# A change to a kernel

A Trainium2 kernel in raw Bass. Each change is traced through the code before it is run; then its result is given, and at the end why.

## The inputs

From the reference program:

~~~python
kernel_name = 'mk_adaln_d1_jaxref_r4_f7cf9a'
~~~

The reference program's inputs, by name, type and shape:

~~~text
L0_attn_x: float32 [4, 1024, 512]
L0_attn_ln1_g: float32 [512]
L0_attn_ln1_b: float32 [512]
L0_attn_ln2_g: float32 [512]
L0_attn_ln2_b: float32 [512]
L0_attn_tm_w: float32 [512]
L0_attn_tm_u: float32 [512]
L0_attn_tm_mu_r: float32 [512]
L0_attn_tm_mu_k: float32 [512]
L0_attn_tm_mu_v: float32 [512]
L0_attn_tm_Wr: float32 [512, 512]
L0_attn_tm_Wk: float32 [512, 512]
L0_attn_tm_Wv: float32 [512, 512]
L0_attn_tm_Wout: float32 [512, 512]
L0_attn_cm_mu_r: float32 [512]
L0_attn_cm_mu_k: float32 [512]
L0_attn_cm_Wr: float32 [512, 512]
L0_attn_cm_Wk: float32 [512, 512]
L0_attn_cm_Wv: float32 [512, 512]
L0_ffn_Wr: float32 [8, 512]
L0_ffn_Wg: float32 [8, 352, 512]
L0_ffn_Wu: float32 [8, 352, 512]
L0_ffn_Wd: float32 [8, 512, 352]
L0_ffn_Wsg: float32 [704, 512]
L0_ffn_Wsu: float32 [704, 512]
L0_ffn_Wsd: float32 [512, 704]
L0_c: float32 [4, 512]
L0_wmod: float32 [512, 3072]
~~~

## The kernel

This version passes the check below. Parts that the changes do not touch are left out, as marked.

~~~python
import math
from contextlib import ExitStack
import concourse.bass as bass
from concourse import mybir
ALU = mybir.AluOpType
ACT = mybir.ActivationFunctionType
AX = mybir.AxisListType
F32 = mybir.dt.float32
F32R = mybir.dt.float32r
I32 = mybir.dt.int32
P = 128
D = 512
# ... lines 13 to 15 left out
NT = N // P
# ... lines 17 to 19 left out
F = 352
FK = -(-F // P)
GU = 2 * F
RAW = C * GU + FK * D
# ... lines 24 to 30 left out
LAG = 4
STEPS = 2 * FU + LAG
# ... lines 33 to 37 left out
GROUPS = [(0, 8), (8, 8), (16, 8), (24, 4), (28, 4)]
GT = max(size for _, size in GROUPS)
# ... lines 40 to 45 stand in the diff
        self.sem = sem
        self.at = {name: i + 1 for i, name in enumerate(names)}
    def done(self, n, name):
        return self.sem, n * len(self.at) + self.at[name]
class Apart:
    def __init__(self, sem, prefix, *names):
        self.sem_of = {name: sem(f"{prefix}_{name}") for name in names}
    def done(self, n, name):
        return self.sem_of[name], n + 1
class Tile:
    def __init__(self, pair, offset, count, first=0):
        self.pair, self.offset, self.count, self.first = pair, offset, count, first
        self.p = offset % 2
        self.n = offset if pair is None else 2 * pair + offset
        self.half = offset // 2 if pair is None else pair + offset // 2
    def back(self, d):
        return Tile(self.pair, self.offset - d, self.count, self.first)
    def real(self):
        return self.pair is not None or self.first <= self.offset < self.count
    def pairs_since(self, first):
        return Tile(self.pair, self.offset - first, NT // 2)
    def only(self, n):
        return self.pair is None and self.n == n
# ... lines 69 to 166 left out
def joined(lead, lag, time_step, channel_step):
    done = -lead
    for n in range(JOIN, NT + lag):
        time_step(Tile(None, n, NT))
        for s in range(done, CHANNEL_UP_TO[n]):
            channel_step(Tile(None, s, NT))
        done = max(done, CHANNEL_UP_TO[n])
    for s in range(done, STEPS + 1):
        channel_step(Tile(None, s, NT))
# ... lines 176 to 188 left out
def in_turn(*stages):
    def body(t):
        for stage_of, lag in stages:
            s = t.back(lag)
            if s.real():
# ... lines 194 to 199 stand in the diff
    def scratch(name, shape, dt=F32):
        return nc.dram_tensor(name, shape, dt).ap()
# ... lines 202 to 210 left out
    with ctx:
        def sem(name):
            return ctx.enter_context(nc.semaphore(name))
# ... lines 214 to 217 left out
        def flat(ap):
            return ap.rearrange("p a b -> p (a b)")
        psum = [ctx.enter_context(nc.psum_tensor(f"bank{i}", [P, D], F32)) for i in range(8)]
# ... lines 221 to 251 left out
        hi, lo = {}, {}
# ... lines 253 to 296 left out
        second = Shelf(nc, w1_at)
        gu_hi, gu_lo, dn_hi, dn_lo = [], [], [], []
        gu_in, dn_in = [], []
# ... lines 300 to 316 left out
        second.at = max(second.at, w1_at + 8 * 4 * C * D + 4 * (2 * D + D + 8 * D))
        h2T = second.put("h2T", [P, 2, C, P + 1])
        xm2_hi = second.put("xm2_hi", [P, 2, C, P], F32R)
        xm2_lo = second.put("xm2_lo", [P, 2, C, P], F32R)
        rs_t = second.put("rs_t", [P, D])
        sr2 = second.put("sr2", [P, 2, D])
        k2_t = second.put("k2_t", [P, D])
        k2_hi = second.put("k2_hi", [P, C, P], F32R)
        k2_lo = second.put("k2_lo", [P, C, P], F32R)
# ... lines 326 to 339 left out
        routing = Shelf(nc, route_at)
# ... lines 341 to 349 left out
        earlier = routing.put("earlier", [P, P], F32R)
# ... lines 351 to 415 left out
        sw_in = [sem(f"sw_in{i}") for i in range(4)]
# ... lines 417 to 455 left out
        rkv_pe = steps("rkv_pe", "r", "k", "v")
# ... lines 457 to 460 left out
        rw_pe = steps("rw_pe", "turned", "out")
        rw_act = steps("rw_act", "rw_hi")
        rw_vec = steps("rw_vec", "rw_lo")
# ... lines 464 to 472 left out
        rk2_pe = steps("rk2_pe", "r2", "k2")
        post2_act = steps("post2_act", "sr2", "relu", "k2")
# ... lines 475 to 477 left out
        y_vec = steps("y_vec", "y")
# ... lines 479 to 493 left out
        dn_pad = sem("dn_pad")
# ... lines 495 to 519 left out
        def product(pe, acc, act_hi, act_lo, w_hi, w_lo):
            chunks = len(act_hi)
            for i in range(chunks):
                pe.matmul(acc, act_hi[i], w_hi[i], start=(i == 0), stop=False)
                pe.matmul(acc, act_hi[i], w_lo[i], start=False, stop=False)
                last = pe.matmul(acc, act_lo[i], w_hi[i], start=False, stop=(i == chunks - 1))
            return last
        def chunks_of(ap, n=C):
            return [ap[:, c, :] for c in range(n)]
# ... lines 529 to 532 left out
        def bank_chunks(bank):
            return bank[:].rearrange("p (c t) -> p c t", c=C)
# ... lines 535 to 541 stand in the diff
            batch = t.n // TPB
            return mod_t_in[batch % 2], 16 * (batch // 2) + 16
# ... lines 544 to 556 left out
        def load_raw_dn(sp, i, dn_rows):
            whole = FK - 1
            sp.dma_start(raw[i][:, C * GU:C * GU + whole * D].rearrange("p (k d) -> p k d", k=whole),
                         dn_rows[0:whole * P, :].rearrange("(k p) d -> p k d", p=P)).then_inc(raw_dn_in[i], 16)
            sp.dma_start(raw[i][0:F - whole * P, C * GU + whole * D:RAW],
                         dn_rows[whole * P:F, :]).then_inc(raw_dn_in[i], 16)
# ... lines 563 to 573 left out
        def _(sp):
            names = ["ln1_g", "ln1_b", "ln2_g", "ln2_b", "mu_r", "mu_k", "mu_v", "mu_r2", "mu_k2"]
            def load_wmod(q):
                for c in range(C):
                    sp.dma_start(wmod[:, c, 2 * q * D:2 * (q + 1) * D],
                                 io["wmod"][c * P:(c + 1) * P, 2 * q * D:2 * (q + 1) * D]).then_inc(wmod_in[q], 16)
            def load_weight(i):
                if 2 <= i < NW - 1:
                    sp.wait_ge(wsplit_lo, i - 1)
                sp.dma_start(staged[i].rearrange("p (c n) -> p c n", c=C),
                             io["w_" + ORDER[i]].rearrange("(c p) n -> p c n", p=P)).then_inc(staged_in[i][0], 16)
# ... lines 585 to 587 left out
            sp.dma_start(cT[:], io["cT"].rearrange("(c p) b -> p c b", p=P)).then_inc(c_in, 16)
# ... lines 589 to 600 left out
            for b in range(B):
                sp.dma_start(flat(mod1[:, b]), mod_d[b, 0:2 * D].partition_broadcast(P)).then_inc(mod1_in, 16)
# ... lines 603 to 608 left out
            sp.dma_start(u_bc[:], io["u"].partition_broadcast(P)).then_inc(u_in, 16)
            sp.dma_start(wrt[:], io["wrT"].rearrange("(c p) e -> p c e", p=P)).then_inc(vec_in, 16)
# ... lines 611 to 631 left out
            def load_hin(t):
                row = sp.snap(t.n * P) if t.pair is not None else t.n * P
# ... lines 634 to 637 left out
            def store_x2(t):
                row = sp.snap(t.n * P) if t.pair is not None else t.n * P
                sp.wait_ge(*x2_vec.done(t.n, "x2"))
                sp.dma_start(x2_d[bass.ds(row, P), :], hin_t[:, t.p, :]).then_inc(x2_out[t.p], 16)
            def load_x2(t):
                row = sp.snap(t.n * P) if t.pair is not None else t.n * P
# ... lines 644 to 647 left out
            def first_x2(t):
                if t.only(JOIN - 1):
# ... lines 650 to 660 stand in the diff
                             io["sh_dn"][i][0:whole * P, :].rearrange("(k p) d -> p k d", p=P)).then_inc(sw_in[2 + i], 16)
                sp.dma_start(dn_in[i][0:F - whole * P, whole, :],
                             io["sh_dn"][i][whole * P:F, :]).then_inc(sw_in[2 + i], 16)
# ... lines 664 to 673 stand in the diff
                    load_gb(0)
                if t.pair is None and t.n == 2 * TPB + LAG + 1:
                    sp.wait_ge(*base_vec.done(TPB - 1, "gated"))
                    load_gb(1)
            def later_x2(t):
                if t.pair is not None or t.n >= 2:
# ... lines 680 to 688 left out
            def load_x2r(t):
                row = t.n * P
                if t.back(2).real():
                    sp.wait_ge(*res_vec.done(t.back(2).n, "x3"))
# ... lines 693 to 700 left out
            def store_xres(t):
                row = t.n * P
                sp.wait_ge(*res_vec.done(t.n, "xres"))
                sp.dma_start(xres_d[row:row + P, :], xr_t[:, t.p, :]).then_inc(xres_out[t.p], 16)
            def store_h3(t):
# ... lines 706 to 715 left out
            def store_rs(v):
# ... lines 717 to 729 left out
                sp.dma_start(sc_rows[:, n % 2, :], h3_d[n * P:(n + 1) * P, :]).then_inc(sc_in[n % 2], 16)
            def load_next_scattered(t):
# ... lines 732 to 745 stand in the diff
            for n in range(24, 26):
                load_scattered(n)
# ... lines 748 to 758 left out
            def load_gu(j):
                if j >= 2:
                    sp.wait_ge(*rw_lo_vec.done(j - 2, "gu_lo"))
                if j >= NJ:
                    load_raw_gu(sp, j % 2, io["sh_gu"][j - NJ])
# ... lines 764 to 839 left out
        def _(pool):
# ... lines 841 to 867 left out
            def rw(t):
                pool.wait_ge(*sr_act.done(t.n, "sr"))
                pool.wait_ge(*post_vec.done(t.n, "vk"))
                if t.back(1).real():
                    pool.wait_ge(*rw_pe.done(t.back(1).n, "turned"))
                pool.tensor_tensor(rw_t, vk_t, sr_t[t.p], ALU.mult).then_inc(rw_pool.sem, 1)
            time_lead, time_lag, time_step = in_turn((diff, -1), (x_rstd, -4), (rw, 1), (h_rstd, -3))
            time_mix(pool, time_lead, time_lag, time_step)
            def rstd_2(t):
# ... lines 877 to 882 left out
            def diff_2(t):
                pool.wait_ge(*h2T_act.done(t.n, "h2T"))
                pool.wait_ge(*mix2_vec.done(t.n, "first_col"))
                pool.tensor_tensor(diff2[:], h2T[:, t.p, :, 1:P + 1], h2T[:, t.p, :, 0:P],
                                   ALU.subtract).then_inc(mix2_pool.sem, 1)
            def rstd_3(t):
                pool.wait_ge(*ln3_vec.done(t.n, "moments"))
                if t.back(1).real():
                    pool.wait_ge(*ln3_pool.done(t.back(1).n, "rstd"))
                pool.tensor_tensor(var2[:, 1:2], mv3[:, t.p, 1:2], eps[:], ALU.add).then_inc(ln3_pool.sem, 1)
                pool.wait_ge(*ln3_pool.done(t.n, "var"))
                pool.tensor_tensor(rstd3[:, t.p, :], var2[:, 1:2], minus_half[:], ALU.pow).then_inc(ln3_pool.sem, 1)
# ... lines 895 to 902 left out
                    scatter(n)
            def route_consts(t):
# ... lines 905 to 910 stand in the diff
                pool.wait_ge(route_const_i, 3)
                pool.tensor_copy(route["iota"][:], iota_i[:]).then_inc(route_const, 1)
                pool.tensor_copy(region[:, 0, :], region_i[:]).then_inc(route_const, 1)
# ... lines 914 to 921 stand in the diff
                    pool.wait_ge(*t1_pe.done(NT - 1, "turned"))
# ... lines 923 to 929 stand in the diff
                      channel_multiplier=0).then_inc(table_const_i, 1)
            pool.iota(first_row_i[:, NPAIR:NJ, :], [[P, NSINGLE], [0, E]], base=0,
# ... lines 932 to 947 left out
            for pair in range(NT // 2):
                for k, (rows, arrived) in enumerate(((cb_y1, y1_in), (cb_y2, y2_in))):
                    if pair >= 2:
                        pool.wait_ge(*(cb_vec.done(pair - 2, "both") if k else cb_act.done(pair - 2, "first")))
                    for a in range(2):
                        n = 2 * pair + a
                        pool.indirect_dma_start(rows[:, pair % 2, a, :], None, ys_d,
                                                bass.IndirectOffsetOnAxis(ap=out_slots[:, k, n:n + 1], axis=0)
                                                ).then_inc(arrived[pair % 2], 16)
        @block.scalar
        def _(act):
            act.wait_ge(c_in, 16)
            act.activation(cT[:], cT[:], ACT.Silu).then_inc(silu_c, 1)
            for i, w in enumerate(ORDER):
# ... lines 962 to 964 left out
                act.activation(flat(hi[w][:]), staged[i], ACT.Copy).then_inc(wsplit_hi, 1)
# ... lines 966 to 975 left out
            def mix_hi(t):
                if t.back(2).real():
                    act.wait_ge(*rkv_pe.done(t.back(2).n, "v"))
# ... lines 979 to 981 left out
            def sr(t):
                if t.back(2).real():
                    act.wait_ge(*rw_pool.done(t.back(2).n, "rw"))
                act.wait_ge(*rkv_pe.done(t.n, "r"))
# ... lines 986 to 989 left out
            def rwhi(t):
                if t.back(1).real():
                    act.wait_ge(*rw_pe.done(t.back(1).n, "out"))
                act.wait_ge(*rw_pe.done(t.n, "turned"))
                act.activation(flat(rw_hi[:]), PS_TR[:], ACT.Copy).then_inc(rw_act.sem, 1)
            time_lead, time_lag, time_step = in_turn((sk, 1), (sr, 0), (rwhi, 2), (mix_hi, -1), (h1T_of, -2))
            time_mix(act, time_lead, time_lag, time_step)
            def h2T_of(t):
# ... lines 998 to 1004 left out
            def mix2_hi(t):
                if t.back(1).real():
                    act.wait_ge(*rk2_pe.done(t.back(1).n, "k2"))
                act.wait_ge(*mix2_vec.done(t.n, "mixed"))
                act.activation(xm2_hi[:].rearrange("p m c t -> p (m c t)"), mix2[:].rearrange("p m c t -> p (m c t)"),
                               ACT.Copy).then_inc(mix2_act.sem, 1)
            def sr2_of(t):
                if t.back(2).real():
                    act.wait_ge(*res_vec.done(t.back(2).n, "xres"))
                act.wait_ge(*rk2_pe.done(t.n, "r2"))
                act.activation(sr2[:, t.p, :], PS_R2[:], ACT.Sigmoid).then_inc(post2_act.sem, 1)
            def k2_of(t):
                if t.back(1).real():
                    act.wait_ge(*tk_pe.done(t.back(1).n, "turned"))
                act.wait_ge(*rk2_pe.done(t.n, "k2"))
                act.activation(k2_t[:], PS_K2[:], ACT.Relu).then_inc(post2_act.sem, 1)
                act.wait_ge(*post2_act.done(t.n, "relu"))
                act.activation(k2_t[:], k2_t[:], ACT.Square).then_inc(post2_act.sem, 1)
            def k2hi(t):
                if t.back(1).real():
                    act.wait_ge(*tk_pe.done(t.back(1).n, "cv"))
                act.wait_ge(*tk_pe.done(t.n, "turned"))
                act.activation(flat(k2_hi[:]), PS_TK[:], ACT.Copy).then_inc(tk_act.sem, 1)
            def h3hi(t):
# ... lines 1029 to 1032 left out
                act.activation(flat(h3_hl[:, 0]), PS_T23[:], ACT.Copy).then_inc(t3_act.sem, 1)
            def store_turned(t):
                row = t.n * P
                act.wait_ge(*t3_vec.done(t.n, "h3_lo"))
# ... lines 1037 to 1044 stand in the diff
                    i = t.n - 3
                    act.wait_ge(dn_pad, 2)
                    act.wait_ge(sw_in[2 + i], 32)
                    act.activation(flat(dn_hi[i][:]), flat(dn_in[i][:]), ACT.Copy).then_inc(sh_split_hi, 1)
            def hidhi(u, follows=True):
# ... lines 1050 to 1052 left out
                act.activation(flat(hid_hi[:]), PS_H[:, 0:FK * P], ACT.Copy).then_inc(u_act.sem, 1)
            def silu(u, bank, follows=True):
# ... lines 1055 to 1057 left out
                act.activation(sg_t[:], PS_G[bank][:, 0:F], ACT.Silu).then_inc(u_act.sem, 1)
# ... lines 1059 to 1065 left out
            def first_turned(t):
# ... lines 1067 to 1069 left out
            def hidhi_of(v):
                if in_fused(v) and v.back(1).real():
                    hidhi(v.back(1).n, v.back(2).real())
            def silu_of(v):
# ... lines 1074 to 1086 left out
            def route_ones_of(t):
# ... lines 1088 to 1091 left out
            def route_exp_of(g):
                if g is not None:
# ... lines 1094 to 1108 stand in the diff
                else:
                    act.wait_ge(*u_pe.done(max(u for u in UNIT if UNIT[u].early and UNIT[u].x_slot == k), "up"))
                act.wait_ge(*x_pe.done(k, "turned"))
                act.activation(flat(ex_x_hi[k % 2]), PS_X[:], ACT.Copy).then_inc(x_act.sem, 1)
            def expert_hi(j, part):
                if part == "gu":
                    act.wait_ge(*u_pe.done(LAST_OF[j - 2], "up"))
                    act.wait_ge(raw_gu_in[j % 2], 16 * (j // 2) + 16)
                    act.activation(flat(gu_hi[j % 2][:]), raw[j % 2][:, 0:C * GU], ACT.Copy).then_inc(rw_hi_act.sem, 1)
                else:
                    act.wait_ge(*u_pe.done(LAST_OF[j - 2], "down"))
                    act.wait_ge(raw_dn_in[j % 2], 32 * (j // 2) + 32)
                    act.activation(flat(dn_hi[j % 2][:]), raw[j % 2][:, C * GU:RAW], ACT.Copy).then_inc(rw_hi_act.sem, 1)
# ... lines 1122 to 1184 left out
        def _(dve):
# ... lines 1186 to 1287 left out
            def z_of(t):
# ... lines 1289 to 1292 left out
            def vk_of(t):
# ... lines 1294 to 1298 left out
            def rwlo(t):
# ... lines 1300 to 1302 left out
            def x2_of(t):
                dve.wait_ge(*rw_pe.done(t.n, "out"))
                dve.wait_ge(hin_in[t.p], 16 * t.half + 16)
                dve.tensor_tensor(hin_t[:, t.p, :], PS_O[:], hin_t[:, t.p, :], ALU.add).then_inc(x2_vec.sem, 1)
            time_lead, time_lag, time_step = in_turn(
# ... lines 1308 to 1311 left out
            def stats_2(t):
                dve.wait_ge(x2_in[t.p], 16 * t.half + 16)
                dve.bn_stats(st2[:, t.p, :], x2_t[:, t.p, :]).then_inc(ln2_vec.sem, 1)
            def moments_2(t):
                bridge(dve, 2, ln2_vec.done(t.n, "stats"))
                dve.bn_aggr(mv2[:, t.p, :], st2[:, t.p, :]).then_inc(ln2_vec.sem, 1)
            def xhat_2(t):
# ... lines 1319 to 1321 left out
                dve.tensor_scalar(xh2[:], x2_t[:, t.p, :], mv2[:, t.p, 0:1], rstd2[:, t.p, :], ALU.subtract,
                                  ALU.mult).then_inc(xh2_vec.sem, 1)
            def first_col_2(t):
                if t.back(1).real():
                    dve.wait_ge(*h2T_act.done(t.back(1).n, "h2T"))
                dve.tensor_tensor(h2T[:, t.p, :, 0:1], h2T[:, 1 - t.p, :, P:P + 1],
                                  keep[:, bass.ds(t.n * C, C)].unsqueeze(2), ALU.mult).then_inc(mix2_vec.sem, 1)
            def mixes_2(t):
                if t.back(1).real():
                    dve.wait_ge(*mix2_act.done(t.back(1).n, "mix_hi"))
                dve.wait_ge(*mix2_pool.done(t.n, "diff"))
                for m, mu in enumerate((MUR2, MUK2)):
                    for c in range(C):
                        last = dve.scalar_tensor_tensor(mix2[:, m, c, :], diff2[:, c, :], vecs[:, mu, c:c + 1],
                                                        h2T[:, t.p, c, 0:P], ALU.mult, ALU.add)
                last.then_inc(mix2_vec.sem, 1)
            def mix_lo_2(t):
                dve.wait_ge(*mix2_act.done(t.n, "mix_hi"))
                dve.tensor_tensor(xm2_lo[:].rearrange("p m c t -> p (m c t)"),
                                  mix2[:].rearrange("p m c t -> p (m c t)"),
                                  xm2_hi[:].rearrange("p m c t -> p (m c t)").bitcast(F32),
                                  ALU.subtract).then_inc(mix2_vec.sem, 1)
            def k2lo(t):
                dve.wait_ge(*tk_act.done(t.n, "k2_hi"))
                dve.tensor_tensor(flat(k2_lo[:]), PS_TK[:], flat(k2_hi[:]).bitcast(F32),
                                  ALU.subtract).then_inc(tk_vec.sem, 1)
# ... lines 1348 to 1354 stand in the diff
                dve.tensor_tensor(sr2[:, t.p, :], sr2[:, t.p, :], x2r_t[:, t.p, :], ALU.add).then_inc(res_vec.sem, 1)
            def gated(t):
                dve.wait_ge(*mod_t_ready(t))
                dve.wait_ge(*res_vec.done(t.n, "x3"))
                dve.tensor_tensor(sr2[:, t.p, :], sr2[:, t.p, :], mod_t[:, t.n // TPB % 2, 0, :], ALU.mult).then_inc(res_vec.sem, 1)
            def xres(t):
                dve.wait_ge(xr_in[t.p], 16 * t.half + 16)
                dve.wait_ge(*res_vec.done(t.n, "gated"))
                dve.tensor_tensor(xr_t[:, t.p, :], xr_t[:, t.p, :], sr2[:, t.p, :], ALU.add).then_inc(res_vec.sem, 1)
            def stats_3(t):
                dve.wait_ge(*res_vec.done(t.n, "xres"))
                dve.bn_stats(st3[:, t.p, :], xr_t[:, t.p, :]).then_inc(ln3_vec.sem, 1)
            def moments_3(t):
                bridge(dve, 3, ln3_vec.done(t.n, "stats"))
                dve.bn_aggr(mv3[:, t.p, :], st3[:, t.p, :]).then_inc(ln3_vec.sem, 1)
            def scaled_3(t):
# ... lines 1371 to 1375 left out
                dve.scalar_tensor_tensor(h3_t[:, t.p, :], xr_t[:, t.p, :], mv3[:, t.p, 0:1], mod_t[:, t.n // TPB % 2, 2, :],
                                         ALU.subtract, ALU.mult).then_inc(ln3_vec.sem, 1)
            def h3_of(t):
                dve.wait_ge(*ln3_pool.done(t.n, "rstd"))
                dve.wait_ge(*ln3_vec.done(t.n, "scaled"))
                dve.scalar_tensor_tensor(h3_t[:, t.p, :], h3_t[:, t.p, :], rstd3[:, t.p, :], mod_t[:, t.n // TPB % 2, 1, :],
                                         ALU.mult, ALU.add).then_inc(ln3_vec.sem, 1)
            def h3lo(t):
                dve.wait_ge(*t3_act.done(t.n, "h3_hi"))
                dve.tensor_tensor(flat(h3_hl[:, 1]), PS_T23[:], flat(h3_hl[:, 0]).bitcast(F32),
                                  ALU.subtract).then_inc(t3_vec.sem, 1)
            def logits_out(t):
                dve.wait_ge(*t3_pe.done(t.n, "logits"))
                dve.tensor_scalar(lg_part[:, t.p, :], PS_LG[:, 0:8], 1.0, None, ALU.mult).then_inc(lg_vec.sem, 1)
                dve.wait_ge(*lg_vec.done(t.n, "part"))
# ... lines 1391 to 1408 stand in the diff
                if t.pair is None and 4 <= t.n <= 5:
                    i = t.n - 4
                    dve.wait_ge(sh_split_hi, i + 3)
                    dve.tensor_tensor(flat(dn_lo[i][:]), flat(dn_in[i][:]), flat(dn_hi[i][:]).bitcast(F32),
                                      ALU.subtract).then_inc(sh_split_lo, 1)
            def hid_rows(u, half, bank):
                dve.wait_ge(*u_act.done(u, "silu"))
                dve.wait_ge(*u_pe.done(u, "up"))
                dve.tensor_tensor(hid[:, half, 0:F], PS_U[bank][:, 0:F], sg_t[:], ALU.mult).then_inc(u_vec.sem_of["hid"], 1)
            def hidlo_rows(u):
                dve.wait_ge(*u_act.done(u, "hid_hi"))
                dve.tensor_tensor(flat(hid_lo[:]), PS_H[:, 0:FK * P], flat(hid_hi[:]).bitcast(F32),
                                  ALU.subtract).then_inc(u_vec.sem_of["hid_lo"], 1)
            def fused_hid(v):
# ... lines 1423 to 1426 left out
            def fused_hidlo(v):
                if in_fused(v) and v.back(1).real():
                    hidlo_rows(v.back(1).n)
            def base_fused(tile, last_unit, follows):
# ... lines 1431 to 1434 left out
                dve.tensor_tensor(gated_t[:], PS_Y[:], gb_t[:], ALU.mult).then_inc(base_vec.sem, 1)
                dve.wait_ge(rs_in, 16 * tile + 16)
                dve.wait_ge(*base_vec.done(tile, "gated"))
                dve.tensor_tensor(rs_t[:], rs_t[:], gated_t[:], ALU.add).then_inc(base_vec.sem, 1)
            def fused_base(v):
# ... lines 1440 to 1446 left out
            def less_max(g):
# ... lines 1448 to 1461 left out
            def softmax_and_first(g):
# ... lines 1463 to 1477 left out
            def row_slots(g):
# ... lines 1479 to 1484 left out
                for k, name in enumerate(("oh1", "oh2")):
                    link(dve.tensor_tensor(tmp, route[name][:, 0:size, :], pos, ALU.mult))
# ... lines 1487 to 1489 left out
            def routing(wait, piece):
                def at(t):
                    g = group_at(t.n, wait)
                    if g is not None:
                        piece(g)
                return at
            def hot_pad(t):
# ... lines 1497 to 1516 stand in the diff
                link(dve.tensor_tensor(summed[:], upto[:], values[:].to_broadcast([P, E, E]), ALU.mult))
# ... lines 1518 to 1696 left out
        def _(pe):
# ... lines 1698 to 1715 left out
            def r(t):
# ... lines 1717 to 1721 left out
                mixed_product(t, 0, "r", PS_R).then_inc(rkv_pe.sem, 1)
            def k(t):
                if t.back(1).real():
                    pe.wait_ge(*post_vec.done(t.back(1).n, "z"))
                mixed_product(t, 1, "k", PS_K).then_inc(rkv_pe.sem, 1)
            def v(t):
                if t.back(2).real():
                    pe.wait_ge(*post_vec.done(t.back(2).n, "vk"))
                mixed_product(t, 2, "v", PS_V[t.p]).then_inc(rkv_pe.sem, 1)
            def trw(t):
                if t.back(1).real():
                    pe.wait_ge(*rw_vec.done(t.back(1).n, "rw_lo"))
                pe.wait_ge(*rw_pool.done(t.n, "rw"))
                turn(pe, PS_TR, rw_t).then_inc(rw_pe.sem, 1)
            def o(t):
                if t.back(1).real():
                    pe.wait_ge(*x2_vec.done(t.back(1).n, "x2"))
                pe.wait_ge(*rw_vec.done(t.n, "rw_lo"))
                product(pe, PS_O[:], chunks_of(rw_hi), chunks_of(rw_lo), chunks_of(hi["o"]),
                        chunks_of(lo["o"])).then_inc(rw_pe.sem, 1)
            time_lead, time_lag, time_step = in_turn((r, 0), (trw, 2), (k, 0), (t1, -2), (v, 0), (o, 2))
            time_mix(pe, time_lead, time_lag, time_step)
            def t2(t):
# ... lines 1745 to 1752 left out
            def r2(t):
                if t.back(1).real():
                    pe.wait_ge(*post2_act.done(t.back(1).n, "sr2"))
                else:
                    pe.wait_ge(*sr_act.done(NT - 1, "sr"))
                pe.wait_ge(*mix2_vec.done(t.n, "mix_lo"))
# ... lines 1759 to 1767 stand in the diff
                    pe.wait_ge(*tk_vec.done(t.back(1).n, "k2_lo"))
# ... lines 1769 to 1777 stand in the diff
                if t.back(1).real():
                    pe.wait_ge(*t3_vec.done(t.back(1).n, "h3_lo"))
                pe.wait_ge(*ln3_vec.done(t.n, "h3"))
                turn(pe, PS_T23, h3_t[:, t.p, :]).then_inc(t3_pe.sem, 1)
            def router(t):
                v = t.back(LAG - 2)
# ... lines 1784 to 1793 left out
            def rows_up(bank, col, slot, w):
                return product(pe, bank[:, 0:F], chunks_of(ex_x_hi[slot]), chunks_of(ex_x_lo[slot]),
# ... lines 1796 to 1807 left out
            def fused_up(v):
# ... lines 1809 to 1821 left out
                pe.wait_ge(*lg_vec.done(v.n + LAG - 3, "copied"))
                g = group_at(v.n + LAG, 3)
                if g is not None:
                    pe.wait_ge(route_vec, g * ROUTE_OPS + ROUTE_RANK)
                rows_up(PS_U[0], F, 1, v.p).then_inc(u_pe.sem_of["up"], 1)
            def fused_down(v):
                if not in_fused(v) or not v.back(1).real():
                    return
# ... lines 1830 to 1835 stand in the diff
                rows_down(w.p, w.p == 0, w.p == 1)
            def rank(g):
# ... lines 1838 to 1847 left out
            def rank_in_step(t):
                g = group_at(t.n, 2)
                if g is not None:
                    v = t.back(LAG)
                    if in_fused(v):
                        pe.wait_ge(*u_vec.done(v.n, "hid"))
                    pe.wait_ge(*lg_vec.done(t.n - 3, "copied"))
                    rank(g)
# ... lines 1856 to 1875 stand in the diff
                    pe.wait_ge(*x_vec.done(unit.k, "lo"))
                    if unit.begins:
                        pe.wait_ge(*rw_lo_vec.done(unit.load, "gu_lo"))
                elif not unit.half:
# ... lines 1880 to 1885 left out
                elif u == EARLY0 + 1:
                    pe.wait_ge(*t3_vec.done(NT - 1, "h3_lo"))
                    pe.wait_ge(*y_vec.done(NT - 1, "y"))
# ... lines 1889 to 1893 left out
                rows_up(PS_U[unit.slot], F, unit.x_slot, unit.weights).then_inc(u_pe.sem_of["up"], 1)
# ... lines 1895 to 1901 left out
            def down(u):
                unit = UNIT[u]
                if unit.routed:
                    if unit.k:
                        pe.wait_ge(*y_row_vec.done(unit.k - 1, "y"))
                    else:
                        pe.wait_ge(*base_vec.done(SPLIT - 1, "gated"))
                    if unit.begins:
                        pe.wait_ge(*rw_lo_vec.done(unit.load, "dn_lo"))
                elif not unit.half:
                    if u != LATE0:
                        pe.wait_ge(*base_vec.done(unit.n - 1, "gated"))
# ... lines 1914 to 1940 left out
def kernel(**inputs):
# ... lines 1942 to 1955 left out
        both = np.concatenate([gate.transpose(0, 2, 1), up.transpose(0, 2, 1)], axis=2)
# ... lines 1957 to 1963 left out
    io = {name: nc.dram_tensor("in_" + name, v.shape, mybir.dt.from_np(v.dtype), kind="ExternalInput").ap()
# ... lines 1965 to 1969 left out
~~~

## The check

Each version is built for the chip and then run in the instruction-level simulator with its race detector on. The run must end, and the outputs must be finite and agree with the reference within bounds. A version can fail by a data race, a semaphore race, a deadlock, NaN or inf, wrong values, a read of memory that it has not written, or a refusal by the build. The simulator fills memory that was never written with NaN and refuses most reads of bytes that still belong to an earlier tile.

## Change 1, to the kernel above

~~~diff
--- before.py
+++ after.py
@@ -40,6 +40,7 @@
 assert all(n0 + size == n1 for (n0, size), (n1, _) in zip(GROUPS, GROUPS[1:] + [(NT, 0)]))
 LN_1E8 = 18.420680743952367
 JOIN = 29
+RAMP = 4
 CHANNEL_UP_TO = {29: -2, 30: -1, 31: 0, 32: 0, 33: 1, 34: 2}
 class Steps:
     def __init__(self, sem, *names):
@@ -194,6 +195,21 @@
                 stage_of(s)
     lags = [lag for _, lag in stages]
     return max(0, -min(lags)), max(0, max(lags)), body
+def by_phase(before, ramp, middle, steady):
+    def body(t):
+        if t.n < 0:
+            stages = before
+        elif t.n < RAMP:
+            stages = ramp
+        elif t.n == RAMP:
+            stages = middle
+        else:
+            stages = steady
+        for stage_of, lag in stages:
+            s = t if lag is None else t.back(lag)
+            if lag is None or s.real():
+                stage_of(s)
+    return body
 def build(nc, io, out):
     x_d = io["x"].rearrange("b t d -> (b t) d")
     out_d = out.rearrange("b t d -> (b t) d")
@@ -535,7 +551,11 @@
         PS_R, PS_K, PS_T1, PS_O, PS_TR = psum[0:5]
         PS_V = psum[5:7]
         PS_R2, PS_T23, PS_K2, PS_TK = psum[0], psum[2], psum[4], psum[6]
-        PS_CV = PS_K2
+        PS_RAMP = psum[7]
+        def k2_bank(n):
+            return PS_K2 if n else PS_RAMP
+        def cv_bank(n):
+            return PS_RAMP if n < RAMP else PS_K2
         PS_LG = psum[3][:, F:F + 16]
         PS_RANK = psum[3][:, F + 16:F + 16 + (GT + 1) * E].rearrange("p (t e) -> p t e", e=E)
         def mod_t_ready(t):
@@ -650,11 +670,16 @@
                     sp.wait_ge(*lnh_vec.done(NT - 1, "h"))
                     for n in range(2):
                         load_x2(Tile(None, n, NT))
+            def load_shared_gu(i):
+                sp.dma_start(flat(gu_in[i][:]), io["sh_gu"][i]).then_inc(sw_in[i], 16)
+            def shared_gate_up(t):
+                if t.only(NT):
+                    sp.wait_ge(*rkv_pe.done(NT - 1, "v"))
+                    for i in range(2):
+                        load_shared_gu(i)
             time_lead, time_lag, time_step = in_turn((store_x2, 3), (load_x, -5), (store_h, -3), (spare_rows, 0),
                                                      (load_hin, 2), (first_x2, 0))
             time_mix(sp, time_lead, time_lag, time_step)
-            def load_shared_gu(i):
-                sp.dma_start(flat(gu_in[i][:]), io["sh_gu"][i]).then_inc(sw_in[i], 16)
             def load_shared_dn(i):
                 whole = FK - 1
                 sp.dma_start(dn_in[i][:, 0:whole, :],
@@ -664,10 +689,7 @@
             def load_gb(batch):
                 sp.dma_start(gb_t[:], mod_d[batch, 5 * D:6 * D].partition_broadcast(P)).then_inc(gb_in, 16)
             def load_shared(t):
-                if t.pair is None and t.n == 0:
-                    for i in range(2):
-                        load_shared_gu(i)
-                if t.pair is None and t.n == 1:
+                if t.only(1):
                     sp.wait_ge(*rw_pe.done(NT - 1, "out"))
                     for i in range(2):
                         load_shared_dn(i)
@@ -732,14 +754,17 @@
                 for n in scattered_at(t.n + 1):
                     load_scattered(n)
             lead, _, channel_step = in_turn((load_mod, 0), (load_x2r, 0), (load_xr, 0), (load_shared, 0), (load_rs, LAG),
-                                            (store_xres, 1), (store_h3, 1), (later_x2, -4), (store_rs, LAG))
+                                            (store_xres, 1), (later_x2, -4), (store_h3, 1), (store_rs, LAG))
             def channel_step_and_rows(t):
                 if t.only(0):
                     sp.wait_ge(*rkv_pe.done(NT - 1, "v"))
                     sp.wait_ge(zero_out, 16 * (SPARE // P))
                 channel_step(t)
                 load_next_scattered(t)
-            joined(lead, time_lag, time_step, channel_step_and_rows)
+            def time_step_and_gate_up(t):
+                shared_gate_up(t)
+                time_step(t)
+            joined(lead, time_lag, time_step_and_gate_up, channel_step_and_rows)
             def load_last_scattered(n):
                 sp.dma_start(last_rows(n), h3_d[n * P:(n + 1) * P, :]).then_inc(sc_last_in[n // 30], 16)
             wait_a2(sp)
@@ -905,6 +930,8 @@
                 if t.n != 1:
                     return
                 pool.wait_ge(*rw_pe.done(NT - 1, "out"))
+                for i in range(2):
+                    pool.memset(dn_in[i][F % P:P, FK - 1, :], 0.0).then_inc(dn_pad, 1)
                 pool.iota(iota_i[:], [[0, GT], [1, E]], base=-E, channel_multiplier=0).then_inc(route_const_i, 1)
                 pool.iota(region_i[:], [[REGION, E]], base=0, channel_multiplier=0).then_inc(route_const_i, 1)
                 pool.memset(ones_made[:], 1.0).then_inc(route_const_i, 1)
@@ -914,8 +941,21 @@
                 pool.tensor_copy(carry[:, 0, :], region_i[:]).then_inc(route_const, 1)
                 pool.affine_select(out=earlier_made[:], in_=ones_made[:], compare_op=ALU.is_gt, fill=0.0, base=0,
                                    pattern=[[1, P]], channel_multiplier=-1).then_inc(route_const, 1)
-            lead, _, channel_step = in_turn((diff_2, -1), (rstd_3, 1), (rstd_2, -3),
-                                            (route_consts, 0))
+            def later_diff_2(t):
+                if not t.only(1):
+                    diff_2(t)
+            def late_rstd_3(t):
+                if t.n < RAMP - 1:
+                    rstd_3(t)
+            before = [(diff_2, -1), (rstd_2, -3)]
+            ramp = [(later_diff_2, -1), (late_rstd_3, 2), (rstd_2, -3), (route_consts, 0)]
+            middle = [(diff_2, -1), (late_rstd_3, 2), (rstd_3, 1), (rstd_2, -3)]
+            steady = [(diff_2, -1), (rstd_3, 1), (rstd_2, -3)]
+            channel_step = by_phase(before, ramp, middle, steady)
+            def time_step_with_diff(t):
+                if t.only(NT):
+                    diff_2(Tile(None, 1, NT))
+                time_step(t)
             def channel_step_and_scatter(t):
                 if t.only(-2):
                     wait_h_rows(pool)
@@ -923,7 +963,7 @@
                     pool.memset(h2T[:, 1, :, P:P + 1], 0.0).then_inc(const_ready, 1)
                 channel_step(t)
                 scatter_ready(t)
-            joined(lead, time_lag, time_step, channel_step_and_scatter)
+            joined(3, time_lag, time_step_with_diff, channel_step_and_scatter)
             pool.wait_ge(*y_vec.done(NT - 1, "y"))
             pool.memset(y_rows[:, 0, :], 0.0).then_inc(pads_zero, 1)
             pool.iota(first_row_i[:, 0:NPAIR, :], [[R, NPAIR], [0, E]], base=0,
@@ -1037,8 +1077,8 @@
                 act.dma_start(h3T_d[row:row + P, :], h3_hl[:].rearrange("p m c t -> p (m c t)").bitcast(F32)
                               ).then_inc(h3T_out, 16)
             def shared_hi(t):
-                if t.pair is None and 1 <= t.n <= 2:
-                    i = t.n - 1
+                if t.only(0) or t.only(2):
+                    i = t.n // 2
                     act.wait_ge(sw_in[i], 16)
                     act.activation(flat(gu_hi[i][:]), flat(gu_in[i][:]), ACT.Copy).then_inc(sh_split_hi, 1)
                 if t.pair is None and 3 <= t.n <= 4:
@@ -1094,15 +1134,26 @@
                     ex = route["ex"][:, 0:GROUPS[g][1], :]
                     act.wait_ge(route_vec, g * ROUTE_OPS + ROUTE_LESS_MAX)
                     act.activation(ex, ex, ACT.Exp).then_inc(route_exp, 1)
-            lead, _, channel_step = in_turn((sr2_of, 0), (k2_of, 0), (hidhi_of, LAG), (mix2_hi, -1), (silu_of, LAG),
-                                            (k2hi, 0), (h3hi, 2), (store_turned, 2), (h2T_of, -2), (shared_hi, 0),
-                                            (first_turned, 0), (route_ones_of, 0))
+            def first_hi(t):
+                if t.only(0):
+                    shared_hi(t)
+            def later_hi(t):
+                if not t.only(0):
+                    shared_hi(t)
+            before = [(mix2_hi, -1), (h2T_of, -2)]
+            ramp = [(sr2_of, 0), (first_hi, 0), (k2hi, 1), (mix2_hi, -1), (h3hi, 2), (k2_of, 0), (store_turned, 2), (h2T_of, -2),
+                    (later_hi, 0), (first_turned, 0), (route_ones_of, 0)]
+            middle = [(sr2_of, 0), (k2hi, 1), (k2_of, 0), (mix2_hi, -1), (silu_of, LAG), (k2hi, 0), (h3hi, 2),
+                      (store_turned, 2), (h2T_of, -2), (later_hi, 0)]
+            steady = [(sr2_of, 0), (k2_of, 0), (hidhi_of, LAG), (mix2_hi, -1), (silu_of, LAG), (k2hi, 0), (h3hi, 2),
+                      (store_turned, 2), (h2T_of, -2)]
+            channel_step = by_phase(before, ramp, middle, steady)
             def channel_step_and_exp(t):
                 if t.only(-2):
                     wait_h_rows(act)
                 channel_step(t)
                 route_exp_of(group_at(t.n, 0))
-            joined(lead, time_lag, time_step, channel_step_and_exp)
+            joined(2, time_lag, time_step, channel_step_and_exp)
             def routed_x_hi(k):
                 if k >= 2:
                     act.wait_ge(*u_pe.done(ROUTED0 + k - 2, "up"))
@@ -1348,7 +1399,7 @@
             def y_of(t):
                 dve.wait_ge(*tk_pe.done(t.n, "cv"))
                 dve.wait_ge(*post2_act.done(t.n, "sr2"))
-                dve.tensor_tensor(sr2[:, t.p, :], PS_CV[:], sr2[:, t.p, :], ALU.mult).then_inc(y_vec.sem, 1)
+                dve.tensor_tensor(sr2[:, t.p, :], cv_bank(t.n)[:], sr2[:, t.p, :], ALU.mult).then_inc(y_vec.sem, 1)
             def x3(t):
                 dve.wait_ge(x2r_in[t.p], 16 * t.half + 16)
                 dve.wait_ge(*y_vec.done(t.n, "y"))
@@ -1391,18 +1442,14 @@
                 dve.tensor_tensor(logits[:, bass.ds(t.n, 1), :].rearrange("p a e -> p (a e)"), lg_part[:, t.p, :],
                                   PS_LG[:, 8:16], ALU.add).then_inc(lg_vec.sem, 1)
             def pads(t):
-                if t.pair is None and t.n == 0:
-                    dve.wait_ge(*rw_pe.done(NT - 1, "out"))
-                    for i in range(2):
-                        dve.memset(dn_in[i][F % P:P, FK - 1, :], 0.0).then_inc(dn_pad, 1)
-                if t.pair is None and t.n == 2:
+                if t.only(2):
                     for p in range(2):
                         dve.wait_ge(x2_out[p], 16 * (NT // 2))
                     dve.memset(hid[:, :, F:FK * P], 0.0).then_inc(hid_pad, 1)
                     dve.wait_ge(hid_pad, 1)
             def shared_lo(t):
-                if t.pair is None and 2 <= t.n <= 3:
-                    i = t.n - 2
+                if t.only(0) or t.only(3):
+                    i = t.n // 3
                     dve.wait_ge(sh_split_hi, i + 1)
                     dve.tensor_tensor(flat(gu_lo[i][:]), flat(gu_in[i][:]), flat(gu_hi[i][:]).bitcast(F32),
                                       ALU.subtract).then_inc(sh_split_lo, 1)
@@ -1497,20 +1544,40 @@
                 if t.n == 2:
                     dve.wait_ge(route_const, 4)
                     dve.tensor_scalar(hot[:, GT, :], route["iota"][:, 0, :], 0.0, None, ALU.mult)
+            def later_first_col(t):
+                if not t.only(1):
+                    first_col_2(t)
+            def later_mixes(t):
+                if not t.only(1):
+                    mixes_2(t)
+            before = [(first_col_2, -1), (mixes_2, -1), (mix_lo_2, -1), (stats_2, -3), (moments_2, -3), (xhat_2, -2)]
+            ramp = [(later_first_col, -1), (later_mixes, -1), (scaled_3, 2), (h3_of, 2), (k2lo, 1), (logits_out, 3),
+                    (xhat_2, -2), (stats_2, -3), (moments_2, -3), (mix_lo_2, -1), (h3lo, 2), (pads, 0), (shared_lo, 0),
+                    (hot_pad, 0), (y_of, 1), (x3, 1), (gated, 1), (xres, 1), (stats_3, 1), (moments_3, 1)]
+            middle = [(logits_out, 3), (first_col_2, -1), (mixes_2, -1), (scaled_3, 2), (h3_of, 2), (k2lo, 1), (mix_lo_2, -1),
+                      (y_of, 1), (x3, 1), (gated, 1), (xres, 1), (stats_3, 1), (moments_3, 1), (xhat_2, -2), (fused_hid, LAG),
+                      (k2lo, 0), (h3lo, 2), (scaled_3, 1), (h3_of, 1), (stats_2, -3), (moments_2, -3), (shared_lo, 0),
+                      (y_of, 0)]
+            steady = [(logits_out, 3), (routing(3, row_slots), None), (routing(0, less_max), None),
+                      (first_col_2, -1), (x3, 1), (gated, 1), (xres, 1), (mixes_2, -1), (fused_hidlo, LAG), (mix_lo_2, -1),
+                      (stats_3, 1), (moments_3, 1), (xhat_2, -2), (fused_hid, LAG), (k2lo, 0), (h3lo, 2),
+                      (routing(1, softmax_and_first), None), (routing(2, second), None),
+                      (scaled_3, 1), (h3_of, 1), (stats_2, -3), (moments_2, -3),
+                      (fused_base, LAG), (shared_lo, 0), (y_of, 0)]
+            channel_step = by_phase(before, ramp, middle, steady)
             def one_step(t):
                 if t.only(-1):
                     wait_h_rows(dve)
                     dve.wait_ge(const_ready, CONSTS + 1)
-                for stage_of, lag in ((logits_out, 3), (routing(3, row_slots), None), (routing(0, less_max), None),
-                                      (first_col_2, -1), (x3, 1), (gated, 1), (xres, 1), (mixes_2, -1), (fused_hidlo, LAG), (mix_lo_2, -1),
-                                      (stats_3, 1), (moments_3, 1), (xhat_2, -2), (fused_hid, LAG), (k2lo, 0), (h3lo, 2),
-                                      (routing(1, softmax_and_first), None), (routing(2, second), None),
-                                      (scaled_3, 1), (h3_of, 1), (stats_2, -3), (moments_2, -3),
-                                      (fused_base, LAG), (pads, 0), (shared_lo, 0), (hot_pad, 0), (y_of, 0)):
-                    s = t if lag is None else t.back(lag)
-                    if lag is None or s.real():
+                channel_step(t)
+            def time_step_and_mixes(t):
+                if t.only(NT):
+                    for stage_of, s in ((z_of, t.back(1)), (x2_of, t.back(3)), (first_col_2, Tile(None, 1, NT)),
+                                        (vk_of, t.back(1)), (rwlo, t.back(2)), (mixes_2, Tile(None, 1, NT))):
                         stage_of(s)
-            joined(3, time_lag, time_step, one_step)
+                else:
+                    time_step(t)
+            joined(3, time_lag, time_step_and_mixes, one_step)
             for i in range(2):
                 dve.memset(raw[i][F % P:P, RAW - D:RAW], 0.0).then_inc(raw_pad, 1)
             def running(values, out):
@@ -1759,9 +1826,11 @@
                 product(pe, PS_R2[:], chunks_of(xm2_hi[:, 0]), chunks_of(xm2_lo[:, 0]), chunks_of(hi["r2"]),
                         chunks_of(lo["r2"])).then_inc(rk2_pe.sem, 1)
             def k2(t):
-                if t.back(1).real():
+                if t.n > RAMP:
                     pe.wait_ge(*y_vec.done(t.back(1).n, "y"))
-                product(pe, PS_K2[:], chunks_of(xm2_hi[:, 1]), chunks_of(xm2_lo[:, 1]), chunks_of(hi["k2"]),
+                elif t.n > 1:
+                    pe.wait_ge(*post2_act.done(t.back(1).n, "relu"))
+                product(pe, k2_bank(t.n)[:], chunks_of(xm2_hi[:, 1]), chunks_of(xm2_lo[:, 1]), chunks_of(hi["k2"]),
                         chunks_of(lo["k2"])).then_inc(rk2_pe.sem, 1)
             def tk(t):
                 if t.back(1).real():
@@ -1769,9 +1838,12 @@
                 pe.wait_ge(*post2_act.done(t.n, "k2"))
                 turn(pe, PS_TK, k2_t).then_inc(tk_pe.sem, 1)
             def cv(t):
-                pe.wait_ge(*post2_act.done(t.n, "relu"))
+                if t.n == 0 or t.n >= RAMP:
+                    pe.wait_ge(*post2_act.done(t.n, "relu"))
+                else:
+                    pe.wait_ge(*y_vec.done(t.back(1).n, "y"))
                 pe.wait_ge(*tk_vec.done(t.n, "k2_lo"))
-                product(pe, PS_CV[:], chunks_of(k2_hi), chunks_of(k2_lo), chunks_of(hi["v2"]),
+                product(pe, cv_bank(t.n)[:], chunks_of(k2_hi), chunks_of(k2_lo), chunks_of(hi["v2"]),
                         chunks_of(lo["v2"])).then_inc(tk_pe.sem, 1)
             def t3(t):
                 pe.wait_ge(*h2T_act.done(min(t.n + 3, NT - 1), "h2T"))
@@ -1830,6 +1902,8 @@
                 w = v.back(1)
                 if w.n < 2:
                     pe.wait_ge(sh_split_lo, w.n + 3)
+                if w.n == 0:
+                    pe.wait_ge(*y_vec.done(RAMP - 1, "y"))
                 if w.p == 0 and w.back(2).real():
                     pe.wait_ge(*base_vec.done(w.back(2).half, "gated"))
                 pe.wait_ge(*u_vec.done(w.n, "hid_lo"))
@@ -1856,20 +1930,27 @@
             def later_r2(t):
                 if not t.only(0):
                     r2(t)
-            lead, _, before_rank = in_turn((later_r2, 0), (k2, 0), (fused_up, LAG), (tk, 0), (t3, 2), (fused_down, LAG), (cv, 0))
-            _, _, after_rank = in_turn((router, 2), (t2, -2))
-            def channel_step(t):
-                before_rank(t)
-                rank_in_step(t)
-                after_rank(t)
-            def time_step_with_r2(t):
-                if t.only(NT + 1):
+            def later_k2(t):
+                if not t.only(0):
+                    k2(t)
+            before = [(t2, -2)]
+            ramp = [(later_r2, 0), (tk, 1), (later_k2, 0), (t3, 2), (cv, 1), (router, 2), (t2, -2)]
+            middle = [(r2, 0), (tk, 1), (k2, 0), (cv, 1), (fused_up, LAG), (tk, 0), (t3, 2), (cv, 0), (router, 2), (t2, -2)]
+            steady = [(r2, 0), (k2, 0), (fused_up, LAG), (tk, 0), (t3, 2), (fused_down, LAG), (cv, 0),
+                      (rank_in_step, None), (router, 2), (t2, -2)]
+            channel_step = by_phase(before, ramp, middle, steady)
+            def time_step_with_first(t):
+                if t.only(NT):
                     trw(t.back(2))
                     r2(Tile(None, 0, NT))
                     o(t.back(2))
+                elif t.only(NT + 1):
+                    trw(t.back(2))
+                    k2(Tile(None, 0, NT))
+                    o(t.back(2))
                 else:
                     time_step(t)
-            joined(2, time_lag, time_step_with_r2, channel_step)
+            joined(2, time_lag, time_step_with_first, channel_step)
             def up(u):
                 unit = UNIT[u]
                 if unit.routed:
~~~

### Trace

1. Hunks in the diff's order.
- `RAMP = 4` and `by_phase`: pick a stage list by step (before, 0..3, 4, later).
- Banks: `PS_CV` goes. `PS_RAMP = psum[7]`; `k2_bank(n)` is `PS_K2` (psum[4]) for n≥1 and psum[7] for n=0; `cv_bank(n)` is psum[7] for n<4, else psum[4].
- SP: the `gu_in` loads move to time step NT behind `rkv_pe` "v"; `later_x2` goes before `store_h3`.
- Pool: pad memsets of `dn_in` arrive; `diff_2(1)` moves to step NT; `rstd_3` lags by 2 in the ramp.
- ACT: phase lists; `gu_hi[0]` at step 0, `gu_hi[1]` at step 2; `k2hi` lags by 1 in the ramp.
- DVE: `y_of` reads `cv_bank`; pads leave; `gu_lo` at steps 0 and 3; phase lists; `first_col_2(1)` and `mixes_2(1)` at NT.
- PE: `k2` and `cv` use the new banks and waits; `fused_down` gains a wait on y(3); `k2(0)` runs at NT+1.

2. Interleaving: `CHANNEL_UP_TO` gives step -1 after n=31, none after 32, step 0 after 33, step 1 after 34. So r2(0) at 32 and k2(0) at 33 precede step 0, where `later_r2` and `later_k2` skip tile 0. The `rk2_pe` order r2(0), k2(0), r2(1), k2(1) is what `Steps.done` counts.

3. Does `mix2_vec` keep its order? DVE emits first_col, mixed and mix_lo of tile 0 at step -1, then first_col(1) and mixed(1) at NT, then mix_lo(1) at step 0, where the later_ wrappers skip tile 1. Pool's diff(1) waits first_col(1), emitted before `vk_of(31)`; Pool's rw(31) comes after diff(1). DVE reaches mixes(1) after `rwlo(30)`, which depends on rw(30) from Pool's n=31. No cycle.

4. Do the `ln3` counts hold? DVE step 2 emits scaled(0), h3(0), then stats(1), moments(1); step 4 emits scaled(2), h3(2), stats(3), moments(3), scaled(3), h3(3). Tile order is kept. Pool's `late_rstd_3` gives tiles 0, 1, 2 at steps 2, 3, 4, then `rstd_3` gives 3 at step 4 and 4 at step 5. Each once.

5. Could SP block? At step 1 `store_h3(0)` waits for h3(0), made in DVE step 2. The x2 load of tile 5 is now ahead of it, and DVE's stats_2(5) comes later in step 2. x2r and xr of tile 1 precede it as well. That suspicion closes on `(later_x2, -4), (store_h3, 1)`.

6. Shared weights: ACT raises `sh_split_hi` at steps 0, 2, 3, 4; DVE waits 1, 2, 3, 4 at steps 0, 3, 4, 5. The counts match. `gu_in` loads now wait only for `rkv_pe.done(NT - 1, "v")`, where the old ones also followed a `zero_out` wait; the placement of `gu_in`, `gu_hi` and `gu_lo` is left out, so no overlap can be asserted. The `dn_in` pads still wait on `rw_pe` "out", now on Pool, over SBUF partitions 96..127, disjoint from the DMA's rows 0..95; ACT waits `dn_pad` 2.

7. PE waits for the banks. k2(1) writes psum[4]; its old tenant is `PS_TR`, whose last reader `rwlo(31)` was awaited by o(31). k2(2..4) wait for relu of the tile before; k2(5) waits y(4). cv(0) waits relu(0), cv(1..3) wait y(n-1), cv(4) waits relu(4). On the writer's side this is consistent. `fused_down` of tile 0 waits y(3), the last ramp reader of psum[7]; whether another fused result shares that bank is left out.

8. Now the readers of each renamed bank. cv's reader `y_of` was changed to `cv_bank(t.n)[:]`. k2's reader is ACT's `k2_of`, printed as `act.activation(k2_t[:], PS_K2[:], ACT.Relu)`. No hunk touches this line, and `PS_K2` is still psum[4]. For tiles 1 and up that is `k2_bank(n)`. For tile 0, `product(pe, k2_bank(t.n)[:], ...)` with n=0 writes psum[7], because 0 is false.

9. What does psum[4] hold when relu(0) runs? `k2_of(0)` waits `rk2_pe.done(0, "k2")`, met after PE's NT+1: trw(31), k2(0). The last write to psum[4] was `turn(pe, PS_TR, rw_t)` for tile 31. Could k2(1) have overwritten it? At step 1 `tk(0)` stands before `later_k2` and waits `post2_act` "k2" of tile 0, hence after relu(0). So relu(0) surely reads the transposed rw of tile 31: written, finite data.

10. Consequence: `k2_t` for tile 0 becomes relu(rw)² of another tile; it is transposed, split and multiplied by v2 in cv(0). y_of(0) carries it into sr2, x3, xres and h3 of the first 128 rows, also into their routing. The true product in psum[7] is overwritten by cv(0) unread.

11. Is a race met first? Against PE, relu(0) follows trw(31) by the k2(0) wait, and k2(1) follows relu(0). DVE's `rwlo(31)` also reads psum[4], and relu(0) waits on nothing after it: two reads of one bank that no semaphore orders. The Trainium skill's PSUM page counts read against read as a collision when simultaneous. In time, relu(0) must follow the twelve matmuls of k2(0), issued after trw(31), while `rwlo(31)` needs only one ACT copy after trw(31); overlap is unlikely, though a strict detector might name it.

12. NaN is not expected: the stale bank was fully written by the transpose, and relu and square keep it finite.

13. Middle step 4: tk(3), cv(3), tk(4), cv(4) keep `tk_pe` order, and ACT's k2hi(3), k2_of(4), k2hi(4) meet them; DVE's k2lo(3) and k2lo(4) bracket y_of(3). No hang appears.

14. Weighing: the unread bank of k2(0) is certain on every schedule and corrupts the first tile's channel mix. The possible read-read bank conflict and the unseen overlays rank below. The forecast is finite but wrong values.

Verdict before the run: it gives wrong values (chance of passing: 4 in 100).

### Result

The version failed with a data race.

~~~text
PsumBankConflict: PSUM bank conflict (core 0): DVE READ(bank4) and the earlier Activation READ(bank4) both use PSUM bank 4, partitions 0-31, and nothing orders them: the earlier instruction is Activation instruction #278 and engine DVE is only synchronized with Activation instructions through #274.
Prior Instruction I-4874 : ACT Activation wait:S[rk2_pe]>=2 out=[dt.float32@k2_t_136_set:[[512, 128], [1, 512]]] in=[dt.float32@bank4_set:[[512, 128], [1, 512]], 0, 1, 0] func=ActivationFunctionType.Relu  update:S[post2_act]++1
Current Instruction I-8079 : DVE TensorTensor wait:S[rw_act]>=32 out=[dt.float32r@rw_lo_100_set:[[512, 128], [1, 512]]] in=[dt.float32@bank4_set:[[512, 128], [1, 512]], dt.float32@rw_hi_99_set:[[512, 128], [1, 512]]] op=AluOpType.subtract  update:S[rw_vec]++1
~~~

## Trying a fix

Step 11 named this race: Activation #278 is relu(0), `rk2_pe`>=2, reading bank 4; the DVE instruction is `rwlo(31)`, `rw_act`>=32. Steps 8 and 9 give its root: `k2_of` still names `PS_K2`. It must read `k2_bank(t.n)`, as `k2` writes.

~~~diff
--- before.py
+++ after.py
@@ -1058,5 +1058,5 @@
                     act.wait_ge(*tk_pe.done(t.back(1).n, "turned"))
                 act.wait_ge(*rk2_pe.done(t.n, "k2"))
-                act.activation(k2_t[:], PS_K2[:], ACT.Relu).then_inc(post2_act.sem, 1)
+                act.activation(k2_t[:], k2_bank(t.n)[:], ACT.Relu).then_inc(post2_act.sem, 1)
                 act.wait_ge(*post2_act.done(t.n, "relu"))
                 act.activation(k2_t[:], k2_t[:], ACT.Square).then_inc(post2_act.sem, 1)
~~~

relu(0) now reads psum[7], so bank 4 sees no ACT read between `rwhi(31)` and k2(1), which PE issues after o(31) has waited for `rwlo(31)`. The existing relu(0) wait in cv(0) guards psum[7] before its overwrite. Tiles 1 and up are unchanged. No count or allocation changes. The remaining risk is a second fault in left-out overlays, such as the early `gu_in` load or an earlier tenant of psum[7]; a pass is likely. Chance of passing: 86 in 100.

The patched version failed with a data race.

~~~text
RaceCondition: Serialization hazard (Pool instruction with Q7 core 6 writing SBUF partitions 96-111 then Pool instruction with Q7 core 0 writing SBUF partitions 96-111): the earlier instruction is Pool instruction #219 and engine Pool is only synchronized with Pool instructions through #218 when the current instruction issues; two Q7 cores both reading, or both writing, the same 16 SBUF partitions at the same time can corrupt data and hang the Pool engine (seen on trn2 hardware). Make the Pool engine wait for the earlier instruction's completion before it issues the current one.
Earlier instruction:
I-3722 :  PL TensorTensor wait:S[ln2_pool]>=9 out=[dt.float32@rstd2_58_set:[[2, 128], [1, 1]]] in=[dt.float32@var2_57_set:[[2, 128], [1, 1]], dt.float32@minus_half_60_set:[[1, 128], [1, 1]]] op=AluOpType.pow  update:S[ln2_pool]++1
Current instruction:
[cut]
~~~

### A second try, on top of the first

The bank 4 conflict is gone; a second fault that it hid now shows. Pool #219 is the `pow` of `rstd_2`: it waits for `ln2_pool`>=9, the variance of tile 4 at two counts a tile, and raises the tenth. In step 1 `route_consts` follows `(rstd_2, -3)`. The change's new `dn_in` memsets start at partition 96 (352 % 128), so their core 0 writes partitions 96-111, where core 6 writes `rstd2`. The current instruction is cut; the first memset is likely. `rw_pe` "out" does not order Pool's own #219. The same slip follows: the first iota's core 6 may overlap core 0 of a memset. Repair both edges: wait for `ln2_pool` 10 before the memsets and `dn_pad` 2 after. The two memsets share one core mapping and need no wait between them.

~~~diff
--- before.py
+++ after.py
@@ -931,6 +931,8 @@
                     return
                 pool.wait_ge(*rw_pe.done(NT - 1, "out"))
+                pool.wait_ge(ln2_pool.sem, (t.back(-3).n + 1) * len(ln2_pool.at))
                 for i in range(2):
                     pool.memset(dn_in[i][F % P:P, FK - 1, :], 0.0).then_inc(dn_pad, 1)
+                pool.wait_ge(dn_pad, 2)
                 pool.iota(iota_i[:], [[0, GT], [1, E]], base=-E, channel_multiplier=0).then_inc(route_const_i, 1)
                 pool.iota(region_i[:], [[REGION, E]], base=0, channel_multiplier=0).then_inc(route_const_i, 1)
~~~

The first wait is (4 + 1) * 2 = 10, which completes #219 before core 0 touches partitions 96-111. The second completes both memsets before the full-partition iotas. Both await only earlier Pool work, so they add no cycle, and no semaphore gains an increment. The form of `ln2_pool` is inferred from the message and its siblings. A hidden overlay around `gu_in` or `dn_in` remains the main risk, smaller than the likelihood of a pass. Chance of passing: 83 in 100.

The patched version passed the check.

The run confirms both tries: bank 4 is free of the clash, and the two waits on Pool end the Q7 hazard; nothing was run on a chip. The patch cures both faults and keeps the change. Pool gives up its overlap around the pad memsets. The wait for `dn_pad` before the iotas was not tested alone. The two-count form of `ln2_pool` was inferred, since the body of `rstd_2` is left out. That the cut instruction is the first memset is also inferred, from its core 0 on partitions 96-111.

## Why change 1 failed

Two engines that read one PSUM bank and quadrant with nothing to order them conflict, by the message; the Trainium skill's PSUM page says that such reads collide when they overlap. Before the change, k2(0) came after o(31), which had waited for `rw_lo`, so the Relu followed `rwlo(31)`. Now k2(0) precedes o(31) and writes bank 7, while the Relu still reads `PS_K2`, bank 4.

The second fault has its own rule. Q7 cores are counted from an operand's start partition, and program order on Pool does not hold one core back for another. With the pads on DVE, the first iota was the next Pool instruction after `rstd_2`. It likely covers all partitions, as `rstd2` does, so each core kept its own 16.

Both faults matter on a chip. The Relu takes the wrong data on any schedule, and overlapping reads raise `PSUM_COLLISION`; the hazard of two cores on the same 16 partitions is real on trn2 (not run).

The trace in hindsight. Steps 8 to 10 found the stale operand `PS_K2[:]`, and step 11 even named the reported pair. Step 11 then set it aside: "overlap is unlikely, though a strict detector might name it". An estimate of time does not stand in for an order. The estimate also left out DVE's own queue: ACT's `mix2_hi` awaits mixes(1) before Relu(0), and mixes(1) stands ahead of `rwlo(31)` on DVE.

Step 14 therefore ranked "wrong values" as certain and the conflict as possible. The detector stops before outputs are compared, so the wrong values of step 10 are real in the code but were not seen in a run. The patched version lacks them.

Step 6 followed the pads to Pool and checked that partitions 96..127 are "disjoint from the DMA's rows 0..95". It did not ask which cores serve a memset that starts at partition 96, nor which Pool instructions stand before and after it. That question finds the second fault.

To carry over. When a change moves one tile's product to another PSUM bank and issues it earlier, check every reader of the old name, and treat two engines' reads of one bank and quadrant with no semaphore path between them as a conflict, whatever the likely timing. When it moves an instruction to Pool, compare its start partition with those of the Pool instructions around it that no wait orders, and wait where different cores would touch the same 16 partitions, unless one only reads and the other only writes bytes that do not overlap.
